# A change to a kernel

A Trainium2 kernel in raw Bass. Each change is traced through the code before it is run; then its result is given, and at the end why.

## The inputs

From the reference program:

~~~python
kernel_name = 'mk_seq_postln_d1_jaxref_r4_6c9aba'
~~~

The reference program's inputs, by name, type and shape:

~~~text
L0_attn_x: float32 [1, 4096, 256]
L0_attn_Wq: float32 [256, 256]
L0_attn_bq: float32 [256]
L0_attn_Wk: float32 [256, 64]
L0_attn_bk: float32 [64]
L0_attn_Wv: float32 [256, 64]
L0_attn_bv: float32 [64]
L0_attn_Wo: float32 [256, 256]
L0_attn_bo: float32 [256]
L0_ffn_W_r: float32 [256, 256]
L0_ffn_W_k: float32 [256, 256]
L0_ffn_W_v: float32 [256, 256]
L0_ffn_mu_r: float32 [256]
L0_ffn_mu_k: float32 [256]
~~~

## The kernel

This version passes the check below. Parts that the changes do not touch are left out, as marked.

~~~python
from contextlib import ExitStack
import concourse.bass as bass
from concourse import mybir
F32 = mybir.dt.float32
BF16 = mybir.dt.bfloat16
ALU = mybir.AluOpType
ACT = mybir.ActivationFunctionType
AX_X = mybir.AxisListType.X
P = 128
HEADS = 16
GROUPS = 4
HPG = HEADS // GROUPS
WINDOW = 128
BLK = 128
SUB = 32
NSUB = BLK // SUB
TILE_KEYS = WINDOW + SUB
SB_BLKS = 4
SB = SB_BLKS * BLK
# ... lines 20 to 33 stand in the diff
    S, D = out.shape[1], out.shape[2]
    DH = D // HEADS
    DKV = GROUPS * DH
    DC = D // P
    NBLK = S // BLK
    NSB = S // SB
    QCH = D // P
    NCH = QCH + 1
    ROWS = NREP * DH
    SCALE = float(DH) ** -0.5
    assert 2 * DKV == P and ROWS == 96 and NBLK % SB_BLKS == 0 and NSB % 2 == 0
    N_COLS = NCH + 2 * DC
    MU_COL = NCH
    assert QCH * 2 == HPG and GROUPS * SUB == BLK
    out_blk = out.rearrange("b (t p) d -> (b t) p d", p=BLK)
    q_dram = nc.dram_tensor("q_parts", [2, PARTS, SB_BLKS, QCH, P, BLK], BF16, kind="Internal").ap()
# ... lines 50 to 52 left out
    MAX_IN = 16 * MPARTS
    with ExitStack() as ctx:
        def sb(name, shape, dt=F32):
            return ctx.enter_context(nc.sbuf_tensor(name, shape, dt))
        def bank(name, dt=F32):
# ... lines 58 to 69 left out
        rest_w = sb("rest_w", [P, D + DC * D + 3 * DC * D])
        bo_b = rest_w[:, 0:D]
        wo = rest_w[:, D:D + DC * D].rearrange("p (c n) -> p c n", c=DC)
        w_t = rest_w[:, D + DC * D:].rearrange("p (w c n) -> p w c n", w=3, c=DC)
        minus_half = sb("minus_half", [P, 1])
        warm = sb("warm", [P, 1])
        idle_rows = sb("idle_rows", [P, 512], BF16)
        x_in = sb("x_in", [P, 2, SB_BLKS, D])
        x_bo = sb("x_bo", [P, 2, SB_BLKS, D])
        x_t = sb("x_t", [P, 2, DC, SB])
        kv_proj = sb("kv_proj", [P, SB])
        rest = sb("rest", [P, NCH, SB])
        parts = sb("parts", [P, NCH, PARTS, SB], BF16)
# ... lines 83 to 93 stand in the diff
        att_c = sb("att_c", [P, DC, BLK])
        y1 = sb("y1", [P, D])
        stats1 = sb("stats1", [P, 6])
        mv1 = sb("mv1", [P, 2])
        var1 = sb("var1", [P, 1])
        rstd1 = sb("rstd1", [P, 1])
        shift1 = sb("shift1", [P, 1])
        x2 = sb("x2", [P, 3, D])
        x2_t = sb("x2_t", [P, DC, 1 + SB])
        diff = sb("diff", [P, DC, BLK])
        mix = sb("mix", [P, 2, DC, BLK])
        tanh_r = sb("tanh_r", [P, D])
        relu_k = sb("relu_k", [P, DC, BLK])
        act_k = sb("act_k", [P, DC, BLK])
        gated = sb("gated", [P, D])
        y2 = sb("y2", [P, D])
# ... lines 110 to 114 left out
        out_t = sb("out_t", [P, 2, D])
        max_ps = [bank(f"max_ps{i}") for i in range(2)]
        score_ps = [bank(f"score_ps{i}") for i in range(2)]
        av_ps = bank("av_ps")
        gen0 = bank("gen0")
        gen1 = bank("gen1")
        proj_ps = bank("proj_ps")
# ... lines 122 to 124 left out
        s_zero = sem("s_zero")
# ... lines 126 to 134 left out
        s_val = sem("s_val")
# ... lines 136 to 149 left out
        s_score = sem("s_score")
        s_exp = sem("s_exp")
        s_prob = sem("s_prob")
# ... lines 153 to 158 left out
        s_att_c = sem("s_att_c")
# ... lines 160 to 179 left out
        s_rstd2 = sem("s_rstd2")
        s_shift2 = sem("s_shift2")
        s_out = sem("s_out")
        s_store = [sem("s_store0"), sem("s_store1")]
        def later(t, n):
            return not isinstance(t, int) or t >= n
        def at(j, par, d):
            return (j + d) % SB_BLKS, par ^ ((j + d) // SB_BLKS & 1)
# ... lines 188 to 196 stand in the diff
            return max_ps[i % 2]
        block = ctx.enter_context(nc.Block())
        def run(eng, start, step, tail=None):
            def superblock(s, par, left=2):
                for j in range(SB_BLKS):
                    step(s, j, par, project=left > 0, coming=left > 1, maxima=left > 0 or j < SB_BLKS - 1,
                         scores=True)
            start()
# ... lines 205 to 209 left out
            for j in range(SB_BLKS, SB_BLKS + 5):
                step(NSB - 1, j, 1, project=False, coming=False, maxima=False, scores=False)
            if tail:
                tail()
        def behind(t, j, scores, n):
            return later(t, n) and (scores or j - n < SB_BLKS)
        @block.sync
        def _(sp):
            def load_x(s, par):
                if later(s, 2):
# ... lines 220 to 222 left out
                if later(s, 2):
# ... lines 224 to 226 left out
            def spill_q(s, par, m):
                sp.wait_ge(s_lo, s * NCH + m + 2)
                sp.nop(nofuse=True)
                for a in range(PARTS):
                    sp.dma_start(q_dram[par, a, :, m].rearrange("j p t -> p j t"),
                                 parts[:, 1 + m, a, :].rearrange("p (j t) -> p j t", t=BLK)).then_inc(s_spill_q, 16)
            def spill_k(s):
                sp.wait_ge(s_lo, s * NCH + 1)
                sp.nop(nofuse=True)
                sp.dma_start(k_dram[:, :, bass.ds(s * SB, SB)].rearrange("a p t -> p a t"),
                             parts[0:DKV, 0]).then_inc(s_spill_k, 16)
            def stack_k(s, par, rep):
                if rep == 0:
                    sp.wait_ge(s_spill_k, s * 16 + 16)
                    if later(s, 2):
                        sp.wait_ge(s_score, scored(s * SB_BLKS - SB_BLKS - 1, NSCORE - 1))
                    sp.nop(nofuse=True)
                src = k_dram[K_PART[rep]].rearrange("(g d) t -> d g t", d=DH)
                if not later(s, 1):
                    sp.dma_start(ks[rep * DH:(rep + 1) * DH, par, :, WINDOW:], src[:, :, 0:SB]).then_inc(s_stack0, 16)
                else:
                    sp.dma_start(ks[rep * DH:(rep + 1) * DH, par],
                                 src[:, :, bass.ds(s * SB - WINDOW, WINDOW + SB)]).then_inc(s_stack0, 16)
            def stack_q(s, par, first, done):
                lo, hi = (0, 1) if first else (1, SB_BLKS)
                sp.wait_ge(s_spill_q, s * SPILLS + SPILLS)
                if later(s, 2):
                    sp.wait_ge(s_score, scored(s * SB_BLKS - SB_BLKS - 1, NSCORE - 1))
                for rep in range(NREP):
                    sp.dma_start(qs[rep * DH:(rep + 1) * DH, par, lo:hi].rearrange("d j (m x) g t -> d (j m) (x g t)", m=QCH),
                                 q_dram[par, Q_PART[rep], lo:hi].rearrange("j m (d y) t -> d (j m) (y t)", d=DH)
                                 ).then_inc(done, 16)
            def max_in(t, j, par):
                sp.wait_ge(s_maxrow, t + 1)
                sp.nop(nofuse=True)
                for a in range(MPARTS):
                    sp.dma_start(qs[ROWS + a:ROWS + a + 1, par, j].rearrange("a h g t -> a (h g t)"),
                                 max_rows[a::MPARTS, j % 2]).then_inc(s_maxin, 16)
            def store(t, buf):
                sp.wait_ge(s_out, t + 1)
                sp.nop(nofuse=True)
                sp.dma_start(out_blk[t], out_t[:, buf]).then_inc(s_store[buf], 16)
# ... lines 269 to 280 left out
            def step(s, j, par, project, coming, maxima, scores):
                t = s * SB_BLKS + j
                if project and j == 0:
# ... lines 284 to 286 left out
                if maxima:
                    max_in(t + 1, *at(j, par, 1))
                if project and j == 0:
                    spill_q(s + 1, 1 - par, 0)
                    spill_q(s + 1, 1 - par, 1)
                if project and j == 1:
# ... lines 293 to 295 left out
                if project and j == 2:
# ... lines 297 to 299 left out
                if behind(t, j, scores, 5):
                    store(t - 5, (j - 5) % 2)
            def tail():
                for buf in range(2):
                    sp.wait_ge(s_store[buf], 16 * (NBLK // 2) + 1)
# ... lines 305 to 307 left out
        def _(pool):
            def x_plus_bo(s, par):
                if later(s, 2):
                    pool.wait_ge(s_y1, (s - 1) * SB_BLKS)
                pool.wait_ge(s_x[par], loaded(s, par))
                nc.gpsimd.tensor_tensor(x_bo[:, par], x_in[:, par],
                                        bo_b.unsqueeze(1).to_broadcast([P, SB_BLKS, D]), ALU.add).then_inc(s_xbo, 1)
            def low_part(s, m):
                pool.wait_ge(s_mid, s * NCH + m + 1)
                nc.gpsimd.tensor_tensor(parts[:, m, 2], rest[:, m], parts[:, m, 1], ALU.subtract).then_inc(s_lo, 1)
# ... lines 318 to 328 stand in the diff
                pool.wait_ge(done, u + 1)
                nc.gpsimd.tensor_scalar(shift[:, :], mv[:, 0:1], out_[:, 0:1], -1.0, ALU.mult,
                                        ALU.mult).then_inc(shifted, 1)
            def start():
                nc.gpsimd.memset(minus_half[:, :], -0.5).then_inc(s_const, 1)
                nc.gpsimd.memset(ident[:, :], 0.0).then_inc(s_const, 1)
                nc.gpsimd.memset(edge_f[:, :, :], 0.0).then_inc(s_const, 1)
                nc.gpsimd.memset(first_f[:, :, :], 0.0).then_inc(s_const, 1)
                pool.wait_ge(s_const, 4)
                nc.gpsimd.affine_select(out=ident[:, :], in_=ident[:, :], compare_op=ALU.not_equal, fill=1.0, base=0,
                                        pattern=[[-1, P]], channel_multiplier=1).then_inc(s_ident, 1)
                nc.gpsimd.affine_select(out=first_f[:, :, :], in_=first_f[:, :, :], compare_op=ALU.is_ge, fill=MASKED,
                                        base=-WINDOW, pattern=[[SUB, NSUB], [1, TILE_KEYS]],
                                        channel_multiplier=0).then_inc(s_const, 1)
                pool.wait_ge(s_ident, 1)
                for h in range(HPG):
                    q = slice(h * SUB, (h + 1) * SUB)
                    pool.wait_ge(s_const, 5 + 3 * h)
                    nc.gpsimd.affine_select(out=edge_f[q, 0], in_=edge_f[q, 0], compare_op=ALU.is_gt, fill=MASKED,
                                            base=0, pattern=[[1, SUB]], channel_multiplier=-1).then_inc(s_const, 1)
                    nc.gpsimd.affine_select(out=edge_f[q, 1], in_=edge_f[q, 1], compare_op=ALU.is_ge, fill=MASKED,
                                            base=0, pattern=[[-1, SUB]], channel_multiplier=1).then_inc(s_const, 1)
                    nc.gpsimd.affine_select(out=first_f[q, :, WINDOW:], in_=first_f[q, :, WINDOW:],
                                            compare_op=ALU.is_ge, fill=MASKED, base=0, pattern=[[0, NSUB], [-1, SUB]],
                                            channel_multiplier=1).then_inc(s_const, 1)
                pool.wait_ge(s_const, 5 + 3 * HPG)
# ... lines 355 to 362 left out
            def step(s, j, par, project, coming, maxima, scores):
                t = s * SB_BLKS + j
                ahead = project and later(s, 1)
                f2, f3, f4 = (behind(t, j, scores, n) for n in (2, 3, 4))
                def difference(u):
# ... lines 368 to 372 left out
                    k0 = u % SB_BLKS * BLK
                    nc.gpsimd.tensor_tensor(diff[:, :, :], x2_t[:, :, k0 + 1:k0 + 1 + BLK], x2_t[:, :, k0:k0 + BLK],
                                            ALU.subtract).then_inc(s_diff, 1)
                if f3:
                    difference(t - 3)
                if scores and t:
                    mask(t, 0, j % 2)
                if scores:
                    mask(t, 1, j % 2)
                if ahead and j == 0:
# ... lines 383 to 408 stand in the diff
            def high_part(s, m, ps=None):
                act.wait_ge(s_proj, s * NCH + m + 1)
                if later(s, 1):
                    if m:
                        act.wait_ge(s_spill_q, s * SPILLS)
                    else:
                        act.wait_ge(s_spill_k, s * 16)
                nc.scalar.activation(parts[:, m, 0], (ps or proj_ps)[:, 0:SB], ACT.Identity,
                                     bias=small_cols[:, m:m + 1]).then_inc(s_hi, 1)
                if m == 0:
                    if later(s, 1):
                        act.wait_ge(s_vtr, s)
                    nc.scalar.activation(kv_proj[:, :], (ps or proj_ps)[:, 0:SB], ACT.Identity,
                                         bias=small_cols[:, 0:1]).then_inc(s_pcp, 1)
            def middle_part(s, m):
# ... lines 424 to 433 stand in the diff
                nc.scalar.activation(warm[:, :], minus_half[:, :], ACT.Exp)
                act.wait_ge(s_first, 16)
                for m in range(NCH):
                    high_part(0, m, (proj_ps, max_ps[0], max_ps[1])[m])
                    if m:
                        middle_part(0, m - 1)
                middle_part(0, NCH - 1)
# ... lines 441 to 443 left out
                high_part(1, 2, av_ps)
                act.wait_ge(s_spill_q, SPILLS)
                for rep in range(NREP):
                    act.dma_start(qs[rep * DH:(rep + 1) * DH, 0, 0].rearrange("d (m x) g t -> d m (x g t)", m=QCH),
                                  q_dram[0, Q_PART[rep], 0].rearrange("m (d y) t -> d m (y t)", d=DH)
                                  ).then_inc(s_stack0, 16)
                middle_part(1, 1)
                middle_part(1, 2)
            def step(s, j, par, project, coming, maxima, scores):
                t = s * SB_BLKS + j
                ahead = project and later(s, 1)
                f1, f2, f3, f5 = (behind(t, j, scores, n) for n in (1, 2, 3, 5))
                def att_t_copy():
                    act.wait_ge(s_av, t)
# ... lines 458 to 465 stand in the diff
                        act.wait_ge(s_x2tr, u - 2)
                        act.wait_ge(s_y2, u - 2)
                    nc.scalar.activation(x2[:, u % 3], y1[:, :], ACT.Identity, bias=shift1[:, 0:1],
                                         scale=rstd1[:, 0:1]).then_inc(s_x2, 1)
                def x2_t_copy(u):
                    act.wait_ge(s_x2tr, u + 1)
                    if u >= SB_BLKS:
                        act.wait_ge(s_mix, (u - 2) * 4)
                    k0 = 1 + u % SB_BLKS * BLK
                    nc.scalar.copy(x2_t[:, :, k0:k0 + BLK],
                                   gen1[:, 0:DC * BLK].rearrange("p (c q) -> p c q", q=BLK)).then_inc(s_x2t, 1)
                def tanh(u):
                    act.wait_ge(s_r, u + 1)
                    nc.scalar.activation(tanh_r[:, :], gen0[:, 0:D], ACT.Tanh, scale=0.5).then_inc(s_tanh, 1)
                def relu(u):
                    act.wait_ge(s_k, u + 1)
                    nc.scalar.activation(relu_k[:, :, :], gen0[:, 0:DC * BLK].rearrange("p (c q) -> p c q", q=BLK),
# ... lines 483 to 486 left out
                def second_norm(u):
# ... lines 488 to 490 left out
                    nc.scalar.activation(out_t[:, u % 2], y2[:, :], ACT.Identity, bias=shift2[:, 0:1],
                                         scale=rstd2[:, 0:1]).then_inc(s_out, 1)
                if scores and t:
                    exps(t, 0, j % 2)
                if scores:
                    exps(t, 1, j % 2)
                if ahead and j == 0:
# ... lines 498 to 504 stand in the diff
                if f1:
# ... lines 506 to 521 stand in the diff
                    middle_part(s + 1, 2)
# ... lines 523 to 530 stand in the diff
                    x2_t_copy(t - 2)
# ... lines 532 to 538 stand in the diff
            def rest_part(s, m, ps=None):
                dve.wait_ge(s_hi, s * NCH + m + 1)
                if m == 0:
                    dve.wait_ge(s_pcp, s + 1)
                if later(s, 1):
                    dve.wait_ge(s_lo, s * NCH - NCH + m + 1)
                nc.vector.scalar_tensor_tensor(out=rest[:, m], in0=(ps or proj_ps)[:, 0:SB],
                                               scalar=small_cols[:, m:m + 1], in1=parts[:, m, 0],
                                               op0=ALU.add, op1=ALU.subtract).then_inc(s_rest, 1)
            def val_copy(s, par):
# ... lines 549 to 557 stand in the diff
                elif j == 1:
                    dve.wait_ge(s_stack, (s + 1) * STACKS // 2)
                nc.vector.tensor_copy(q_tiles[:, j % 2].rearrange("r n (h q) -> r n h q", q=SUB),
                                      qs[0:ROWS, par, j].rearrange("r h g (n q) -> r (g n) h q", q=SUB)
                                      ).then_inc(s_tiles, 1)
            def tile_max(t, j, i):
                n = min(TPB, NTILE - TPB * i)
                dve.wait_ge(s_maxsc, t * NMAXB + i + 1)
# ... lines 566 to 568 left out
            def turn_max(t, j):
# ... lines 570 to 574 left out
                if later(t, 2):
# ... lines 576 to 580 left out
                dve.wait_ge(done, u * 3 + 1)
                dve.nop(nofuse=True)
                nc.vector.bn_aggr(mv[:, :], stats[:, :]).then_inc(done, 1)
                dve.wait_ge(done, u * 3 + 2)
                nc.vector.tensor_scalar(var[:, :], mv[:, 1:2], EPS, None, ALU.add).then_inc(done, 1)
            def start():
                nc.vector.memset(idle_rows[:, :], 0.0).then_inc(s_idle, 1)
                nc.vector.memset(ks[ROWS:P], 1.0).then_inc(s_zero, 1)
# ... lines 589 to 594 stand in the diff
                dve.wait_ge(s_ident, 1)
                nc.vector.tensor_copy(ident_b[:, :], ident[:, :]).then_inc(s_masks, 1)
                for m in range(NCH):
                    rest_part(0, m, (proj_ps, max_ps[0], max_ps[1])[m])
                val_copy(0, 0)
                dve.wait_ge(s_const, 5 + 3 * HPG)
                for n in range(TPB):
                    nc.vector.tensor_copy(edge_mask[:, n], edge_f[:, :, :]).then_inc(s_masks, 1)
# ... lines 603 to 605 left out
                rest_part(1, 2, av_ps)
# ... lines 607 to 612 left out
            def step(s, j, par, project, coming, maxima, scores):
                t = s * SB_BLKS + j
                ahead = project and later(s, 1)
                f1, f2, f3, f4 = (behind(t, j, scores, n) for n in (1, 2, 3, 4))
                jn = (j + 1) % SB_BLKS
                def token_before(u):
                    if u and u % SB_BLKS == 0:
                        dve.wait_ge(s_x2t, u)
                        nc.vector.tensor_copy(x2_t[:, :, 0:1], x2_t[:, :, SB:SB + 1]).then_inc(s_x2p, 1)
                def mixed(u, w):
# ... lines 623 to 625 left out
                    k0 = u % SB_BLKS * BLK
                    for c in range(DC):
                        nc.vector.scalar_tensor_tensor(
                            out=mix[:, w, c], in0=diff[:, c],
                            scalar=small_cols[:, MU_COL + w * DC + c:MU_COL + w * DC + c + 1],
                            in1=x2_t[:, c, k0:k0 + BLK], op0=ALU.mult, op1=ALU.add).then_inc(s_mix, 1)
                def gate(u):
                    dve.wait_ge(s_v, u + 1)
                    dve.wait_ge(s_tanh, u + 1)
                    nc.vector.scalar_tensor_tensor(out=gated[:, :], in0=tanh_r[:, :], scalar=1.0,
                                                   in1=gen0[:, 0:D], op0=ALU.add, op1=ALU.mult).then_inc(s_gated, 1)
                def second_residual(u):
                    dve.wait_ge(s_gated, u + 1)
                    dve.wait_ge(s_x2, u + 1)
                    if u:
                        dve.wait_ge(s_out, u)
                    nc.vector.scalar_tensor_tensor(out=y2[:, :], in0=gated[:, :], scalar=0.5,
                                                   in1=x2[:, u % 3], op0=ALU.mult, op1=ALU.add).then_inc(s_y2, 1)
# ... lines 644 to 657 stand in the diff
                    tile_q(t + 2, s if j < SB_BLKS - 2 else s + 1, jt, pt)
                def first_residual(u):
                    dve.wait_ge(s_wo_ps, u + 1)
                    dve.wait_ge(s_xbo, u // SB_BLKS + 1)
                    if u:
                        dve.wait_ge(s_x2, u)
                    nc.vector.tensor_tensor(y1[:, :], gen1[:, 0:D], x_bo[:, u // SB_BLKS % 2, u % SB_BLKS],
                                            ALU.add).then_inc(s_y1, 1)
# ... lines 666 to 693 left out
                if maxima and (project or j < SB_BLKS - 2):
# ... lines 695 to 697 left out
                if ahead and j == 1:
                    val_copy(s + 1, 1 - par)
                if coming and j == 3:
                    rest_part(s + 2, 1)
            run(dve, start, step)
        @block.tensor
        def _(pe):
            def project_chunk(s, m, par, ps=None):
# ... lines 706 to 712 stand in the diff
                    pe.wait_ge(s_rest, s * NCH + m)
                    if m == 1:
                        pe.wait_ge(s_pcp, s + 1)
                    if m == 2 and later(s, 2):
                        pe.wait_ge(s_max, ((s - 1) * SB_BLKS + 2) * NMAXB)
                for c in range(DC):
                    ins = nc.tensor.matmul((ps or proj_ps)[:, 0:SB], wqkv[:, c, m * P:(m + 1) * P], x_t[:, par, c],
                                           start=(c == 0), stop=(c == DC - 1))
                ins.then_inc(s_proj, 1)
# ... lines 722 to 728 stand in the diff
                    pe.wait_ge(s_max, ((s - 1) * SB_BLKS + 3) * NMAXB)
                for b in range(SB_BLKS):
                    ins = nc.tensor.transpose(proj_ps[:, b * BLK:(b + 1) * BLK],
                                              kv_proj[:, b * BLK:(b + 1) * BLK], ident[:, :])
                ins.then_inc(s_vtr, 1)
            def max_scores(t, j, par, i, s=0, project=False):
                if i == 0:
                    pe.wait_ge(s_tiles, t + 1)
                    if later(t, 1):
                        pe.wait_ge(s_max, t * NMAXB - 1)
                elif i == 1:
                    if later(t, 1):
                        pe.wait_ge(s_max, t * NMAXB)
                elif j in THREE_BANKS and later(t, 1):
                    if i == 2:
                        if project and later(s, 1) and j == 1:
                            pe.wait_ge(s_rest, s * NCH + NCH + 2)
# ... lines 746 to 752 stand in the diff
                    pe.wait_ge(s_max, t * NMAXB + i - 1)
                tiles = range(TPB * i, min(TPB * (i + 1), NTILE))
                out_ps = max_bank(t, j, i)[:, 0:len(tiles) * TILE_KEYS]
                if later(t, 1):
                    edges = out_ps.rearrange("p (n e k) -> p n e k", n=len(tiles), k=SUB)[:, :, 0::TILE_KEYS // SUB - 1, :]
                    nc.tensor.matmul(edges, ident_b[:, :], edge_mask[:, 0:len(tiles)], start=True, stop=False,
                                     skip_group_check=True)
                for k, tile in enumerate(tiles):
                    g, n = tile // NSUB, tile % NSUB
                    dst = out_ps[:, k * TILE_KEYS:(k + 1) * TILE_KEYS]
                    if not later(t, 1):
                        nc.tensor.matmul(dst, ident_b[:, :], first_mask[:, n], start=(k == 0), stop=False,
                                         skip_group_check=True)
                    k0 = j * BLK + n * SUB
                    ins = nc.tensor.matmul(dst, q_tiles[:, j % 2, tile],
                                           ks[0:ROWS, par, g, k0:k0 + TILE_KEYS], start=False,
# ... lines 769 to 797 stand in the diff
                    nc.tensor.matmul(out_ps[:, :], idle_rows[:, 0:P], idle_rows[:, :], start=True, stop=True)
            def start():
                pe.wait_ge(s_idle, 1)
                keep_running(score_ps[0], 8)
                pe.wait_ge(s_first, 16)
                for m in range(NCH):
                    project_chunk(0, m, 0, (proj_ps, max_ps[0], max_ps[1])[m])
                pe.wait_ge(s_ident, 1)
                v_turn(0)
                for m in range(NCH):
# ... lines 808 to 814 stand in the diff
                keep_running(score_ps[0], 14)
                pe.wait_ge(s_restw, 16)
            def step(s, j, par, project, coming, maxima, scores):
                t = s * SB_BLKS + j
                ahead = project and later(s, 1)
                f1, f2, f3, f4 = (behind(t, j, scores, n) for n in (1, 2, 3, 4))
                jn, pn = at(j, par, 1)
                jv, pv = at(j, par, -1)
                def second_product(u):
                    pe.wait_ge(s_act_k, u + 1)
                    for c in range(DC):
                        ins = nc.tensor.matmul(gen0[:, 0:D], act_k[:, c], w_t[:, 2, c], start=(c == 0),
                                               stop=(c == DC - 1))
                    ins.then_inc(s_v, 1)
                def turn_x2(u):
                    pe.wait_ge(s_x2, u + 1)
                    for c in range(DC):
                        ins = nc.tensor.transpose(gen1[:, c * BLK:(c + 1) * BLK], x2[:, u % 3, c * P:(c + 1) * P],
                                                  ident[:, :])
                    ins.then_inc(s_x2tr, 1)
                def turn_back():
                    pe.wait_ge(s_att_t, t)
                    for h in range(HPG):
                        ins = nc.tensor.transpose(av_ps[:, h * P:(h + 1) * P], att_t[:, h * BLK:(h + 1) * BLK],
                                                  ident[:, :])
                    ins.then_inc(s_atr, 1)
                def turn_attention():
                    pe.wait_ge(s_att, t)
                    for c in range(DC):
                        ins = nc.tensor.transpose(av_ps[:, c * BLK:(c + 1) * BLK], att[:, c * P:(c + 1) * P],
                                                  ident[:, :])
                    ins.then_inc(s_ctr, 1)
                def r_product(u):
# ... lines 848 to 850 left out
                    for c in range(DC):
                        ins = nc.tensor.matmul(gen0[:, 0:D], mix[:, 0, c], w_t[:, 0, c], start=(c == 0),
                                               stop=(c == DC - 1))
                    ins.then_inc(s_r, 1)
                def k_product(u):
                    pe.wait_ge(s_mix, u * 4 + 4)
                    pe.wait_ge(s_tanh, u + 1)
                    for o in range(DC):
                        for c in range(DC):
                            ins = nc.tensor.matmul(gen0[:, o * BLK:(o + 1) * BLK], w_t[:, 1, c, o * P:(o + 1) * P],
                                                   mix[:, 1, c], start=(c == 0), stop=(c == DC - 1))
                    ins.then_inc(s_k, 1)
                def output_product(u):
                    pe.wait_ge(s_att_c, u + 1)
                    if u:
                        pe.wait_ge(s_x2t, u)
                    for c in range(DC):
                        ins = nc.tensor.matmul(gen1[:, 0:D], att_c[:, c], wo[:, c], start=(c == 0),
                                               stop=(c == DC - 1))
                    ins.then_inc(s_wo_ps, 1)
                if maxima:
                    max_scores(t + 1, jn, pn, 0, s, project)
                    max_scores(t + 1, jn, pn, 1, s, project)
                if f4:
                    second_product(t - 4)
                if maxima:
                    max_scores(t + 1, jn, pn, 2, s, project)
                if scores and t:
                    score(t, j, par, 0)
                if f2:
                    output_product(t - 2)
                if scores:
                    score(t, j, par, 1)
                if maxima:
# ... lines 885 to 900 stand in the diff
                if ahead and j == 0:
# ... lines 902 to 917 stand in the diff
                    turn_x2(t - 2)
# ... lines 919 to 925 stand in the diff
def kernel(**inputs):
    import numpy as np
    import concourse.bacc as bacc
    from concourse.bass_utils import run_bass_kernel_spmd
    def given(name):
        return np.asarray(inputs[name])
    x = given("L0_attn_x")
    B, S, D = x.shape
    DH = D // HEADS
    NSB, DC = B * S // SB, D // P
    x_nat = x.reshape(NSB, SB_BLKS, P, D).transpose(0, 2, 1, 3)
    x_feat = x.reshape(NSB, SB, DC, P).transpose(0, 3, 2, 1)
    def by_lane(a):
        return a.reshape(a.shape[:-1] + (GROUPS, 2, 2, DH)).swapaxes(-4, -3).swapaxes(-3, -1).reshape(a.shape)
    wqkv = np.concatenate([given("L0_attn_Wk"), given("L0_attn_Wv"), by_lane(given("L0_attn_Wq"))], axis=1)
    cols = [given("L0_attn_bk"), given("L0_attn_bv"), by_lane(given("L0_attn_bq")), given("L0_ffn_mu_r"),
            given("L0_ffn_mu_k")]
# ... lines 943 to 949 stand in the diff
    arrays, args = {}, []
    for name, a in (("x_nat", x_nat), ("x_feat", x_feat), ("w_first", w_first), ("w_rest", w_rest)):
        arrays[name] = np.ascontiguousarray(a)
        args.append(nc.dram_tensor(name, a.shape, mybir.dt.from_np(a.dtype), kind="ExternalInput").ap())
    args.append(nc.dram_tensor("out_0", x.shape, F32, kind="ExternalOutput").ap())
    attention_channel_mix(nc, *args)
    r = run_bass_kernel_spmd(nc, [arrays], core_ids=[0])
    return r.results[0]["out_0"]
~~~

## The check

Each version is built for the chip and then run in the instruction-level simulator with its race detector on. The run must end, and the outputs must be finite and agree with the reference within bounds. A version can fail by a data race, a semaphore race, a deadlock, NaN or inf, wrong values, a read of memory that it has not written, or a refusal by the build. The simulator fills memory that was never written with NaN and refuses most reads of bytes that still belong to an earlier tile.

## Change 1, to the kernel above

~~~diff
--- before.py
+++ after.py
@@ -20,14 +20,19 @@
 NTILE = GROUPS * NSUB
 TPB = 3
 NMAXB = -(-NTILE // TPB)
-NSCORE = 2 * GROUPS
+HALF = BLK // 2
+PAIRS = GROUPS // 2
+NSCORE = 3 * PAIRS
 PARTS = 3
 MPARTS = 2
 Q_PART = (0, 0, 0, 1, 1, 2)
 K_PART = (0, 1, 2, 0, 1, 0)
 NREP = len(Q_PART)
 VCOL = 32
+ZCOL = 2 * VCOL
 MASKED = -1e30
+VALS = 4
+ZEROS = 12 + PAIRS
 THREE_BANKS = (1, 2, 3)
 EPS = 1e-5
 def attention_channel_mix(nc, x_nat, x_feat, w_first, w_rest, out):
@@ -83,11 +88,12 @@
         qs = sb("qs", [P, 2, SB_BLKS, HPG, GROUPS, BLK], BF16)
         ks = sb("ks", [P, 2, GROUPS, WINDOW + SB], BF16)
         vals = sb("vals", [P, 2, SB_BLKS, GROUPS, VCOL])
+        edge_vals = sb("edge_vals", [P, 2, SB_BLKS, GROUPS, ZCOL])
         q_tiles = sb("q_tiles", [ROWS, 2, NTILE, HPG * SUB], BF16)
         neg_max = sb("neg_max", [P, NTILE])
         max_parts = sb("max_parts", [P, NTILE, MPARTS], BF16)
         max_rows = sb("max_rows", [P, 2, SUB], BF16)
-        probs = sb("probs", [P, 2, NSCORE, HPG * BLK])
+        probs = sb("probs", [P, 2, NSCORE, 2 * HPG * HALF])
         att_t = sb("att_t", [P, HPG * BLK])
         recip = sb("recip", [P, HEADS])
         att = sb("att", [P, D])
@@ -188,9 +194,13 @@
         def loaded(s, par):
             return s * 8 + 16 - 8 * par
         def scored(t, i):
-            if isinstance(t, int) and t == 0:
-                return i // 2 + 1
-            return t * NSCORE - NSCORE // 2 + i + 1
+            if t == 0:
+                return i - i // 3
+            return t * NSCORE - PAIRS + i + 1
+        def masked(t, i):
+            return scored(t, i) + (t * NSCORE + i + 1) // 3
+        def score_bank(t, i):
+            return score_ps[(scored(t, i) + 1) % 2]
         def max_bank(t, j, i):
             if j in THREE_BANKS and later(t, 1):
                 return (max_ps[0], max_ps[1], proj_ps)[i % 3]
@@ -318,11 +328,23 @@
             def mask(t, i, buf):
                 pool.wait_ge(s_exp, scored(t, i))
                 pool.nop(nofuse=True)
-                v = probs[:, buf, i].rearrange("p (h q) -> p h q", q=BLK)
-                sign = 1 if i % 2 else -1
-                nc.gpsimd.affine_select(out=v, in_=v, compare_op=ALU.is_ge if i % 2 else ALU.is_gt, fill=0.0,
-                                        base=0, pattern=[[0, HPG], [sign, BLK]],
-                                        channel_multiplier=-sign).then_inc(s_prob, 1)
+                v = probs[:, buf, i].rearrange("p (n q) -> p n q", q=HALF)
+                def after(v, base):
+                    nc.gpsimd.affine_select(out=v, in_=v, compare_op=ALU.is_ge, fill=0.0, base=base,
+                                            pattern=[[0, 2 * HPG], [1, HALF]], channel_multiplier=-1).then_inc(s_prob, 1)
+                def before(v):
+                    nc.gpsimd.affine_select(out=v, in_=v, compare_op=ALU.is_gt, fill=0.0, base=0,
+                                            pattern=[[0, 2 * HPG], [-1, HALF]], channel_multiplier=1).then_inc(s_prob, 1)
+                if i % 3 == 0:
+                    before(v)
+                elif i % 3 == 1:
+                    after(v, HALF)
+                else:
+                    if t == 0:
+                        pool.wait_ge(s_zero, ZEROS)
+                    before(v)
+                    pool.wait_ge(s_prob, masked(t, i) - 1)
+                    after(v, HALF)
             def rstd(u, var, mv, out_, shift, ready, done, shifted):
                 pool.wait_ge(ready, u * 3 + 3)
                 nc.gpsimd.tensor_tensor(out_[:, :], var[:, :], minus_half[:, :], ALU.pow).then_inc(done, 1)
@@ -383,26 +405,22 @@
                     low_part(s + 1, 1)
                 if f2:
                     rstd(t - 2, var1, mv1, rstd1, shift1, s_ln1, s_rstd1, s_shift1)
-                if scores and t:
+                if scores:
                     mask(t, 2, j % 2)
                 if ahead and j == 2:
                     x_plus_bo(s + 1, 1 - par)
-                if scores:
+                if scores and t:
                     mask(t, 3, j % 2)
-                if scores and t:
-                    mask(t, 4, j % 2)
-                if scores:
-                    mask(t, 5, j % 2)
                 if coming and j == 3:
                     low_part(s + 2, 0)
                 if ahead and j == 0:
                     low_part(s + 1, 2)
-                if scores and t:
-                    mask(t, 6, j % 2)
+                if scores:
+                    mask(t, 4, j % 2)
                 if f4:
                     rstd(t - 4, var2, mv2, rstd2, shift2, s_ln2, s_rstd2, s_shift2)
                 if scores:
-                    mask(t, 7, j % 2)
+                    mask(t, 5, j % 2)
             run(pool, start, step)
         @block.scalar
         def _(act):
@@ -424,10 +442,12 @@
                 act.wait_ge(s_rest, s * NCH + m + 1)
                 nc.scalar.copy(parts[:, m, 1], rest[:, m]).then_inc(s_mid, 1)
             def exps(t, i, buf):
+                rows = slice(HALF if t == 0 and i % 3 == 2 else 0, P)
                 act.wait_ge(s_score, scored(t, i))
                 if i <= 1 and later(t, 2):
                     act.wait_ge(s_av, t - 1)
-                nc.scalar.activation(probs[:, buf, i], score_ps[i % 2][:, :], ACT.Exp, scale=SCALE).then_inc(s_exp, 1)
+                nc.scalar.activation(probs[rows, buf, i], score_bank(t, i)[rows, :], ACT.Exp,
+                                     scale=SCALE).then_inc(s_exp, 1)
             def start():
                 act.dma_start(first[:, :], w_first).then_inc(s_first, 16)
                 act.wait_ge(s_const, 1)
@@ -458,8 +478,8 @@
                     nc.scalar.copy(att_t[:, :], av_ps[:, :]).then_inc(s_att_t, 1)
                 def att_c_copy():
                     act.wait_ge(s_ctr, t)
-                    nc.scalar.copy(att_c[:, :, :],
-                                   av_ps[:, 0:D].rearrange("p (c q) -> p c q", q=BLK)).then_inc(s_att_c, 1)
+                    nc.scalar.copy(att_c[:, :, :].rearrange("p c (a q) -> p c a q", a=2),
+                                   av_ps[:, 0:D].rearrange("p (a c q) -> p c a q", a=2, q=HALF)).then_inc(s_att_c, 1)
                 def first_norm(u):
                     act.wait_ge(s_shift1, u + 1)
                     if u >= 3:
@@ -498,7 +518,7 @@
                     middle_part(s + 1, 1)
                 if f5:
                     second_norm(t - 5)
-                if scores and t:
+                if scores:
                     exps(t, 2, j % 2)
                 if f2:
                     first_norm(t - 2)
@@ -506,16 +526,14 @@
                     att_t_copy()
                 if coming and j == 3:
                     high_part(s + 2, 0)
-                if scores:
+                if scores and t:
                     exps(t, 3, j % 2)
                 if f3:
                     tanh(t - 3)
                 if ahead and j == 0:
                     high_part(s + 1, 2)
-                if scores and t:
+                if scores:
                     exps(t, 4, j % 2)
-                if scores:
-                    exps(t, 5, j % 2)
                 if coming and j == 3:
                     middle_part(s + 2, 0)
                 if ahead and j == 0:
@@ -523,8 +541,6 @@
                 if f3:
                     relu(t - 3)
                     square(t - 3)
-                if scores and t:
-                    exps(t, 6, j % 2)
                 if f1:
                     att_c_copy()
                 if f2:
@@ -532,7 +548,7 @@
                 if coming and j == 3:
                     high_part(s + 2, 1)
                 if scores:
-                    exps(t, 7, j % 2)
+                    exps(t, 5, j % 2)
             run(act, start, step)
         @block.vector
         def _(dve):
@@ -549,9 +565,11 @@
                 dve.wait_ge(s_vtr, s + 1)
                 if later(s, 2):
                     dve.wait_ge(s_av, s * SB_BLKS - 3)
-                nc.vector.tensor_copy(vals[:, par, :, :, 0:DH],
-                                      proj_ps[:, 0:SB].rearrange("p (j x g d) -> p j x g d", x=2, g=GROUPS, d=DH)[:, :, 1]
-                                      ).then_inc(s_val, 1)
+                v = proj_ps[:, 0:SB].rearrange("p (j x g d) -> p j x g d", x=2, g=GROUPS, d=DH)[:, :, 1]
+                nc.vector.tensor_copy(vals[:, par, :, :, 0:DH], v).then_inc(s_val, 1)
+                nc.vector.tensor_copy(edge_vals[HALF:P, par, :, :, 0:DH], v[0:HALF]).then_inc(s_val, 1)
+                nc.vector.tensor_copy(edge_vals[0:HALF, par, 1:, :, VCOL:VCOL + DH], v[HALF:P, 0:SB_BLKS - 1]).then_inc(s_val, 1)
+                nc.vector.tensor_copy(edge_vals[0:HALF, 1 - par, 0, :, VCOL:VCOL + DH], v[HALF:P, SB_BLKS - 1]).then_inc(s_val, 1)
             def tile_q(t, s, j, par):
                 if j == 0:
                     dve.wait_ge(s_stack0, s * STACKS + STACKS)
@@ -589,6 +607,15 @@
                 nc.vector.memset(ks[0:ROWS, 0, :, 0:WINDOW], 0.0).then_inc(s_zero, 1)
                 nc.vector.memset(vals[:, :, :, :, DH:DH + 1], 1.0).then_inc(s_zero, 1)
                 nc.vector.memset(vals[:, :, :, :, DH + 1:], 0.0).then_inc(s_zero, 1)
+                nc.vector.memset(edge_vals[:, :, :, :, 0:DH], 0.0).then_inc(s_zero, 1)
+                nc.vector.memset(edge_vals[:, :, :, :, DH + 1:VCOL + DH], 0.0).then_inc(s_zero, 1)
+                nc.vector.memset(edge_vals[:, :, :, :, VCOL + DH + 1:], 0.0).then_inc(s_zero, 1)
+                nc.vector.memset(edge_vals[HALF:P, :, :, :, DH:DH + 1], 1.0).then_inc(s_zero, 1)
+                nc.vector.memset(edge_vals[0:HALF, :, :, :, DH:DH + 1], 0.0).then_inc(s_zero, 1)
+                nc.vector.memset(edge_vals[HALF:P, :, :, :, VCOL + DH:VCOL + DH + 1], 0.0).then_inc(s_zero, 1)
+                nc.vector.memset(edge_vals[0:HALF, :, :, :, VCOL + DH:VCOL + DH + 1], 1.0).then_inc(s_zero, 1)
+                for i in range(2, NSCORE, 3):
+                    nc.vector.memset(probs[0:HALF, 0, i], 0.0).then_inc(s_zero, 1)
                 nc.vector.memset(x2_t[:, :, 0:1], 0.0).then_inc(s_zero, 1)
                 for buf in range(2):
                     nc.vector.memset(out_t[:, buf, 0:1], 0.0).then_inc(s_store[buf], 1)
@@ -644,14 +671,16 @@
                     moments(u, y2, s_y2, stats2, mv2, var2, s_ln2)
                 def normalise():
                     dve.wait_ge(s_atr, t)
-                    acc = av_ps[:, :].rearrange("p (h g v) -> p h g v", h=HPG, v=VCOL)
-                    rc = recip[:, :].rearrange("p (h g v) -> p h g v", h=HPG, v=1)
+                    acc = av_ps[:, :].rearrange("p (n e v) -> p n e v", e=4, v=VCOL)
+                    rc = recip[:, :].rearrange("p (n e v) -> p n e v", e=4, v=1)
                     nc.vector.reciprocal(rc, acc[:, :, :, DH:DH + 1]).then_inc(s_recip, 1)
                     dve.wait_ge(s_recip, t)
                     if t >= 2:
                         dve.wait_ge(s_ctr, t - 1)
-                    nc.vector.tensor_tensor(att[:, :].rearrange("p (g h v) -> p h g v", g=GROUPS, v=DH),
-                                            acc[:, :, :, 0:DH], rc.to_broadcast([P, HPG, GROUPS, DH]),
+                    acc = av_ps[:, :].rearrange("p (n i a v) -> p n i a v", i=2, a=2, v=VCOL)
+                    rc = recip[:, :].rearrange("p (n i a v) -> p n i a v", i=2, a=2, v=1)
+                    nc.vector.tensor_tensor(att[:, :].rearrange("p (a n i v) -> p n i a v", a=2, i=2, v=DH),
+                                            acc[:, :, :, :, 0:DH], rc.to_broadcast([P, HPG, 2, 2, DH]),
                                             ALU.mult).then_inc(s_att, 1)
                 def tiles_ahead():
                     jt, pt = at(j, par, 2)
@@ -706,7 +735,7 @@
                 if m == 0:
                     pe.wait_ge(s_xt[par], loaded(s, par))
                     if later(s, 2):
-                        pe.wait_ge(s_val, s)
+                        pe.wait_ge(s_val, s * VALS)
                     if later(s, 2):
                         pe.wait_ge(s_max, (s - 1) * SB_BLKS * NMAXB)
                 elif ps is None:
@@ -722,7 +751,7 @@
             def v_turn(s):
                 pe.wait_ge(s_pcp, s + 1)
                 if s == 1:
-                    pe.wait_ge(s_val, 1)
+                    pe.wait_ge(s_val, VALS)
                 else:
                     pe.wait_ge(s_rest, s * NCH + (NCH if later(s, 1) else 1))
                 if later(s, 2):
@@ -746,7 +775,7 @@
                         elif project and later(s, 1) and j == 2:
                             pe.wait_ge(s_rest, s * NCH + 2 * NCH)
                         else:
-                            pe.wait_ge(s_val, s + 2 if project else s + 1)
+                            pe.wait_ge(s_val, (s + 2 if project else s + 1) * VALS)
                     elif i > 2:
                         pe.wait_ge(s_max, t * NMAXB + i - 2)
                 elif i >= 2:
@@ -769,29 +798,52 @@
                                            stop=(k == len(tiles) - 1), skip_group_check=True)
                 ins.then_inc(s_maxsc, 1)
             def score(t, j, par, i):
-                g = i // 2
-                if i == 0 or (i == 1 and not later(t, 1)):
+                if i == (0 if t else 1):
                     pe.wait_ge(s_maxin, t * MAX_IN + MAX_IN)
-                if later(t, 1):
+                if scored(t, i) > 2:
                     pe.wait_ge(s_exp, scored(t, i) - 2)
-                elif i > 1:
-                    pe.wait_ge(s_exp, scored(t, i) - 1)
-                k0 = j * BLK + (WINDOW if i % 2 else 0)
-                nc.tensor.matmul(score_ps[i % 2][:, :].rearrange("p (h q) -> p h q", q=BLK),
-                                 ks[0:ROWS + MPARTS, par, g, k0:k0 + BLK], qs[0:ROWS + MPARTS, par, j, :, g, :],
-                                 start=True, stop=True).then_inc(s_score, 1)
-            def values(t, j, par, half):
-                if half == 0:
-                    pe.wait_ge(s_prob, scored(t, NSCORE - 1))
+                bank, this, last = score_bank(t, i), j * BLK + WINDOW, j * BLK + WINDOW - HALF
+                for x in range(2):
+                    g, cols = i // 3 * 2 + x, slice(x * HPG * HALF, (x + 1) * HPG * HALF)
+                    def product(rows, k0, queries):
+                        n = rows.stop - rows.start
+                        return nc.tensor.matmul(bank[rows, cols].rearrange("p (h q) -> p h q", q=HALF),
+                                                ks[0:ROWS + MPARTS, par, g, k0:k0 + n],
+                                                qs[0:ROWS + MPARTS, par, j, :, g, queries * HALF:(queries + 1) * HALF],
+                                                start=True, stop=True)
+                    if i % 3 == 0:
+                        ins = product(slice(0, P), this - BLK, 0)
+                    elif i % 3 == 1:
+                        ins = product(slice(0, P), this, 1)
+                    else:
+                        if t:
+                            product(slice(0, HALF), last, 1)
+                        ins = product(slice(HALF, P), this, 0)
+                ins.then_inc(s_score, 1)
+            def values(t, j, par, edges):
+                if edges == (t == 0):
+                    pe.wait_ge(s_prob, masked(t, NSCORE - 1))
                     if later(t, 1):
                         pe.wait_ge(s_att_c, t)
-                jk, pk = at(j, par, half - 1)
-                if half or later(t, 1):
-                    for g in range(GROUPS):
-                        ins = nc.tensor.matmul(av_ps[g * VCOL:(g + 1) * VCOL, :], vals[:, pk, jk, g, :],
-                                               probs[:, j % 2, 2 * g + half], start=(half == 0 or not later(t, 1)),
-                                               stop=(half == 1), skip_group_check=True)
-                if half:
+                jk, pk = at(j, par, -1)
+                for p in range(PAIRS):
+                    out_cols = slice(p * HPG * HALF, (p + 1) * HPG * HALF)
+                    for x in range(2):
+                        g, cols = 2 * p + x, slice(x * HPG * HALF, (x + 1) * HPG * HALF)
+                        lo = x * ZCOL
+                        if edges:
+                            ins = nc.tensor.matmul(av_ps[lo:lo + ZCOL, out_cols], edge_vals[:, par, j, g],
+                                                   probs[:, j % 2, 3 * p + 2, cols], start=(t == 0 and p == 0), stop=(t > 0),
+                                                   skip_group_check=True)
+                            continue
+                        if t:
+                            nc.tensor.matmul(av_ps[lo:lo + VCOL, out_cols], vals[:, pk, jk, g],
+                                             probs[:, j % 2, 3 * p, cols], start=(p == 0), stop=False,
+                                             skip_group_check=True)
+                        ins = nc.tensor.matmul(av_ps[lo + VCOL:lo + ZCOL, out_cols], vals[:, par, j, g],
+                                               probs[:, j % 2, 3 * p + 1, cols], start=(t > 0 and p == 0), stop=(t == 0),
+                                               skip_group_check=True)
+                if edges == (t > 0):
                     ins.then_inc(s_av, 1)
             def keep_running(out_ps, n):
                 for _ in range(n):
@@ -808,7 +860,7 @@
                     project_chunk(1, m, 1, (gen0, gen1, av_ps)[m])
                 v_turn(1)
                 keep_running(score_ps[0], 26)
-                pe.wait_ge(s_zero, 5)
+                pe.wait_ge(s_zero, ZEROS)
                 pe.wait_ge(s_masks, 2 + TPB)
                 for i in range(NMAXB):
                     max_scores(0, 0, 0, i)
@@ -885,16 +937,16 @@
                     max_scores(t + 1, jn, pn, 3, s, project)
                     max_scores(t + 1, jn, pn, 4, s, project)
                 if f1:
-                    values(t - 1, jv, pv, 0)
-                if scores and t:
+                    values(t - 1, jv, pv, t == 1)
+                if scores:
                     score(t, j, par, 2)
                 if maxima:
                     max_scores(t + 1, jn, pn, 5, s, project)
                 if f1:
-                    values(t - 1, jv, pv, 1)
+                    values(t - 1, jv, pv, t > 1)
                 if coming and j == 3:
                     project_chunk(s + 2, 0, par)
-                if scores:
+                if scores and t:
                     score(t, j, par, 3)
                 if f3:
                     r_product(t - 3)
@@ -902,16 +954,12 @@
                     project_chunk(s + 1, 2, 1 - par)
                 if ahead and j == 1:
                     v_turn(s + 1)
-                if scores and t:
-                    score(t, j, par, 4)
                 if f1:
                     turn_back()
                 if scores:
-                    score(t, j, par, 5)
+                    score(t, j, par, 4)
                 if f3:
                     k_product(t - 3)
-                if scores and t:
-                    score(t, j, par, 6)
                 if f1:
                     turn_attention()
                 if f2:
@@ -919,7 +967,7 @@
                 if coming and j == 3:
                     project_chunk(s + 2, 1, par)
                 if scores:
-                    score(t, j, par, 7)
+                    score(t, j, par, 5)
             run(pe, start, step)
 def _columns(a, n):
     return a.reshape(n, P).T
@@ -943,7 +991,8 @@
     cols = np.concatenate(cols)
     w_first = np.concatenate([_columns(cols, cols.size // P)]
                              + [wqkv[c * P:(c + 1) * P] for c in range(DC)], axis=1)
-    halves = [given("L0_attn_Wo")] + [given(n).T for n in ("L0_ffn_W_r", "L0_ffn_W_k", "L0_ffn_W_v")]
+    wo = given("L0_attn_Wo").reshape(GROUPS // 2, 2, HPG // 2, 2, DH, D).transpose(3, 0, 2, 1, 4, 5).reshape(D, D)
+    halves = [wo] + [given(n).T for n in ("L0_ffn_W_r", "L0_ffn_W_k", "L0_ffn_W_v")]
     w_rest = np.concatenate([np.broadcast_to(given("L0_attn_bo"), (P, D))]
                             + [w[c * P:(c + 1) * P] for w in halves for c in range(DC)], axis=1)
     nc = bacc.Bacc("TRN2", target_bir_lowering=False, num_devices=1)
~~~

### Trace

1. Hunks in order.
 - Constants: HALF=64, PAIRS=2, NSCORE 8→6, ZCOL=64, VALS=4, ZEROS=14.
 - SBUF: `edge_vals` added, `probs` reshaped.
 - Helpers `scored`, `masked`, `score_bank`: counts on s_score, s_exp, s_prob and the choice between the two score banks.
 - Pool `mask`: three kinds; the edge kind has two selects and, at t=0, an s_zero wait. Pool step order changes.
 - ACT `exps`: row range and bank. `att_c_copy`: new column order. Step order changes.
 - DVE `val_copy`: four copies, four s_val increments. `start`: nine more memsets on s_zero. `normalise`: new views of av_ps, recip, att.
 - PE: three s_val waits scaled by VALS; `score` and `values` rewritten; s_zero wait 14; step order.
 - Host: Wo rows permuted.

2. Space. `edge_vals` is 2·4·4·64·4 = 8192 bytes per partition. `probs` goes from 2·8·512·4 = 32768 to 2·6·512·4 = 24576. The sum does not grow.

3. Counts at t=0. `return i - i // 3` gives i=1→1, 2→2, 4→3, 5→4; tiles 0 and 3 are skipped under `scores and t`. At t=1, `t * NSCORE - PAIRS + i + 1` gives i=0→5 and i=5→10; at t=7, i=0→41, which is 4+36+1. `masked(0,5)` = 4+2 = 6 against increments 1+2+1+2. `masked(1,5)` = 10+4 = 14 against 6+8. `masked(0,2)-1` = 2 is met by tile 1 plus the first edge select. `score_bank` indexes a list with a count, so it needs integer t; the printed `if u and u % SB_BLKS == 0` already branches on such a number, though the loop in `run` is left out.

4. Banks. `(scored + 1) % 2` gives 0,1,0,1 at t=0, then 0 at scored 5, so banks strictly alternate. `pe.wait_ge(s_exp, scored(t, i) - 2)` is exactly the previous reader of that bank. Bank 0 at scored 1 follows only `keep_running` on PE, where matmuls complete in program order.

5. Window arithmetic. Query q of half 0 needs previous keys r>q and current keys r≤q; tile 0 supplies the former, edge rows 64:128 the latter. Half 1 needs current keys r≤64+q', from tile 1 with base 64, and previous keys 64+r with r>q', from edge rows 0:64 at `this - HALF`. In the edge tile, `before` is always true on rows 64 and up, and `after(v, HALF)` always true on rows below 64. Their masks do not disturb each other.

6. Edge rows 0:64 at t=0 have no score. ACT reads only rows 64:128, and DVE zeroes `probs[0:HALF, 0, i]` for i=2,5. Does Pool read them early? `pool.wait_ge(s_zero, ZEROS)` stands before the select. The increments are five old, seven on `edge_vals` and two on `probs`: 14. PE waits for the same value.

7. `edge_vals` contents, DH=16 from ROWS=96. Columns 0:16 are zeroed, with rows 64:128 later holding current values; column 16 is one on rows 64:128 and zero on rows 0:64. The memset `DH + 1:VCOL + DH` covers 17:48, column 48 gets ones on rows 0:64 and zeros elsewhere, and 49:64 is zero. All 64 columns are initialised, and M=64 output rows split into half 0 at lo and half 1 at lo+32. Operand partitions start at 0 or 64 throughout. Copies from PSUM partitions 0:64 to SBUF 64:128 have one tensor input, so no mixed-quadrant input pair arises.

8. Is the next superblock's slot overwritten too soon? `val_copy(s)` writes `edge_vals[0:HALF, 1 - par, 0]`, still owned by block 4(s-1). The wait `s_av >= s*4 - 3` is met when block 4s-4 is finished. For s=1 there is no wait, and the slot is block 0's; its 0:64 probabilities are zero, and at t=0 `max_scores` for jn=1, i=2 waits `s_val >= 8` before `values(0)`. For s=3 it asks s_av≥9, which is block 8. A middle trip holds.

9. The memset of columns 0:16 and 17:48 overlaps later copies with no semaphore wait on DVE between them. The Trainium skill's VectorE page says the next op does not start until the eight-stage pipe empties, and warns about reads after writes on one engine, not this write after write. `val_copy` also waits s_vtr. The machine order is right; the detector's treatment remains a small doubt.

10. `val_copy` readers of proj_ps: `v_turn(1)` waits 4, `project_chunk` waits s·4, `max_scores` waits 8 at s=0. Each count includes all four reads of a superblock, so a rewrite cannot overtake one.

11. PSUM bits in av_ps. For t>0, p=0 issues `start` once in each quadrant 0,1,2,3; the skill's PSUM page says this clears the whole bank in the written quadrants. p=1 then overwrites columns 256:512, and the edge pass accumulates. At t=0 the edge runs first, p=0 starting rows 0:64 and 64:128; p=1 overwrites, and the current tile accumulates on rows lo+32. The wait/increment tests `edges == (t == 0)` and `edges == (t > 0)` select first and second call in both orders.

12. Layout after `turn_back`. Block n is (p, h pair), partition is (hh, q'), free is (x, a, v). `normalise` stores att as (a, n, x, v), so c in `turn_attention` is a, and `att_c_copy` turns (a, hh, q') into c=hh, q=(a q'). The Wo transpose (3,0,2,1,4,5) gives hh, p, h pair, x, v: equal to att_c's rows. Are five-dimensional views legal for `tensor_tensor`, which has three-dimensional patterns? acc reduces to 16×16, rc to 16×16, att to 8×2×16 since n stride 32 and x stride 16 merge. Each fits if the builder merges dimensions; old `memset(vals[:, :, :, :, DH + 1:])` also carries four free dimensions.

13. Deadlock. At t, PE `score` 2 needs exps 0; `score` 3 needs exps 1; `score` 4 needs exps 2, which ACT reaches before `att_t_copy`; `turn_back` needs that copy, fed by the edge pass already issued. ACT tanh needs `r_product`, issued before `score` 4; relu needs `k_product`, after `score` 4, and ACT has exps 4 before relu. `score` 5 needs exps 3. Pool's `low_part(s + 2, 0)` waits on ACT work needing only exps 4. No cycle appears. Overwriting probs buffers at t≥2 is held by `s_av >= t - 1`.

14. Forecast: counts, masks, bits and head order agree. The riskiest new access is the copy into `edge_vals[0:HALF, 1 - par, 0]`, closed by `dve.wait_ge(s_av, s * SB_BLKS - 3)`. Residual doubts are the detector on step 9 and dimension merging in step 12. A pass is expected.

Verdict before the run: it passes the check (chance of passing: 77 in 100).

### Result

The version passed the check. It also gave the right result on a Trainium2 chip.

## Why change 1 passed

A near version failed with a data race:

~~~text
RaceCondition: Serialization hazard (Pool instruction with Q7 core 4 reading SBUF partitions 64-79 then Pool instruction with Q7 core 0 reading SBUF partitions 64-79): the earlier instruction is Pool instruction #37 and engine Pool is only synchronized with Pool instructions through #35 when the current instruction issues; two Q7 cores both reading, or both writing, the same 16 SBUF partitions at the same time can corrupt data and hang the Pool engine (seen on trn2 hardware). Make the Pool engine wait for the earlier instruction's completion before it issues the current one.
Earlier instruction:
[cut]
~~~

From that version to this one (the hunks that bear on the fault; 2 others are left out):

~~~diff
--- before.py
+++ after.py
@@ -33,4 +33,5 @@
 MASKED = -1e30
 VALS = 4
+ZEROS = 12 + PAIRS
 THREE_BANKS = (1, 2, 3)
 EPS = 1e-5
@@ -197,8 +198,8 @@
                 return i - i // 3
             return t * NSCORE - PAIRS + i + 1
+        def masked(t, i):
+            return scored(t, i) + (t * NSCORE + i + 1) // 3
         def score_bank(t, i):
             return score_ps[(scored(t, i) + 1) % 2]
-        def masked(t):
-            return t * 4 * PAIRS + 2 * PAIRS
         def max_bank(t, j, i):
             if j in THREE_BANKS and later(t, 1):
@@ -340,7 +341,9 @@
                     after(v, HALF)
                 else:
-                    after(v[0:HALF], 0)
-                    if t:
-                        before(v[HALF:P])
+                    if t == 0:
+                        pool.wait_ge(s_zero, ZEROS)
+                    before(v)
+                    pool.wait_ge(s_prob, masked(t, i) - 1)
+                    after(v, HALF)
             def rstd(u, var, mv, out_, shift, ready, done, shifted):
                 pool.wait_ge(ready, u * 3 + 3)
@@ -440,9 +443,9 @@
                 nc.scalar.copy(parts[:, m, 1], rest[:, m]).then_inc(s_mid, 1)
             def exps(t, i, buf):
-                rows = HALF if t == 0 and i % 3 == 2 else P
+                rows = slice(HALF if t == 0 and i % 3 == 2 else 0, P)
                 act.wait_ge(s_score, scored(t, i))
                 if i <= 1 and later(t, 2):
                     act.wait_ge(s_av, t - 1)
-                nc.scalar.activation(probs[0:rows, buf, i], score_bank(t, i)[0:rows, :], ACT.Exp,
+                nc.scalar.activation(probs[rows, buf, i], score_bank(t, i)[rows, :], ACT.Exp,
                                      scale=SCALE).then_inc(s_exp, 1)
             def start():
@@ -608,10 +611,10 @@
                 nc.vector.memset(edge_vals[:, :, :, :, DH + 1:VCOL + DH], 0.0).then_inc(s_zero, 1)
                 nc.vector.memset(edge_vals[:, :, :, :, VCOL + DH + 1:], 0.0).then_inc(s_zero, 1)
-                nc.vector.memset(edge_vals[0:HALF, :, :, :, DH:DH + 1], 1.0).then_inc(s_zero, 1)
-                nc.vector.memset(edge_vals[HALF:P, :, :, :, DH:DH + 1], 0.0).then_inc(s_zero, 1)
-                nc.vector.memset(edge_vals[0:HALF, :, :, :, VCOL + DH:VCOL + DH + 1], 0.0).then_inc(s_zero, 1)
-                nc.vector.memset(edge_vals[HALF:P, :, :, :, VCOL + DH:VCOL + DH + 1], 1.0).then_inc(s_zero, 1)
+                nc.vector.memset(edge_vals[HALF:P, :, :, :, DH:DH + 1], 1.0).then_inc(s_zero, 1)
+                nc.vector.memset(edge_vals[0:HALF, :, :, :, DH:DH + 1], 0.0).then_inc(s_zero, 1)
+                nc.vector.memset(edge_vals[HALF:P, :, :, :, VCOL + DH:VCOL + DH + 1], 0.0).then_inc(s_zero, 1)
+                nc.vector.memset(edge_vals[0:HALF, :, :, :, VCOL + DH:VCOL + DH + 1], 1.0).then_inc(s_zero, 1)
                 for i in range(2, NSCORE, 3):
-                    nc.vector.memset(probs[HALF:P, 0, i], 0.0).then_inc(s_zero, 1)
+                    nc.vector.memset(probs[0:HALF, 0, i], 0.0).then_inc(s_zero, 1)
                 nc.vector.memset(x2_t[:, :, 0:1], 0.0).then_inc(s_zero, 1)
                 for buf in range(2):
@@ -814,11 +817,11 @@
                         ins = product(slice(0, P), this, 1)
                     else:
-                        ins = product(slice(0, HALF), this, 0)
                         if t:
-                            ins = product(slice(HALF, P), last, 1)
+                            product(slice(0, HALF), last, 1)
+                        ins = product(slice(HALF, P), this, 0)
                 ins.then_inc(s_score, 1)
             def values(t, j, par, edges):
                 if edges == (t == 0):
-                    pe.wait_ge(s_prob, masked(t))
+                    pe.wait_ge(s_prob, masked(t, NSCORE - 1))
                     if later(t, 1):
                         pe.wait_ge(s_att_c, t)
~~~

The place most exposed was the edge tile's mask on Pool, which needs two selects where the other tiles need one.

In the near version the second select was `before(v[HALF:P])`. Its operand starts at partition 64, so its Q7 core 0 reads partitions 64-79. A full-tile Pool instruction starts at partition 0, and there core 4 reads those partitions. The message names this pair of cores, with Pool synchronized only through #35 when the earlier instruction is #37. The part printed here names no source line. Likely the earlier one is a full-tile select such as `mask(t, 1, j % 2)`, because `after(v[0:HALF], 0)` covers four cores only. `pool.wait_ge(s_exp, scored(t, i))` waits on ScalarE, not on that select.

This version runs `before(v)` and `after(v, HALF)` over all partitions, so each core keeps the same 16. The swapped halves make that harmless: `before` is always true on rows 64 and up, `after` with base 64 always true below. Because Pool now reads the zeroed rows at t=0, `pool.wait_ge(s_zero, ZEROS)` was added, and `masked(t, i) - 1` orders the in-place pair.

The start-up selects on `edge_f[q, 0]` also start at partitions such as 64, but `pool.wait_ge(s_const, 5 + 3 * h)` precedes each change of `q`. The deciding rule, no two Q7 cores unsynchronized both reading, or both writing, the same 16 partitions, comes from the message.

The trace in hindsight. Steps 5 and 6 carried most: full-tile selects harmless, and zeroed rows awaited through 14 increments. No step asked which Q7 core serves which partitions, the danger that the near version met.

Step 9 is false in "no semaphore wait on DVE between them": waits on `s_ident`, `s_hi`, `s_pcp` and `s_vtr` stand there, none on `s_zero`. Step 7's "throughout" holds for the accesses to `edge_vals`, not for the whole change: the output `av_ps[lo + VCOL:lo + ZCOL, out_cols]` starts at partition 32 or 96. Step 13 is false in "needing only exps 4": `middle_part` also waits on `s_rest`, which the DVE's `rest_part` raises after `s_hi`.

The pass settles step 12's guess that the builder accepts the five-dimensional views, and, for the detector, step 9's doubt. Step 3 rested on the left-out loop in `run`. The other counts recompute as stated.

To carry over. When a change splits a Pool instruction by partitions, compare each operand's start partition with its unsynchronized Pool neighbours: a different start gives any 16 partitions that both operands cover to another Q7 core, and where both read or both write them, it needs a wait on the earlier instruction's completion, an explicit drain or a common start.
